# A change to a kernel

A Trainium2 kernel in raw Bass. Each change is traced through the code before it is run; then its result is given, and at the end why.

## The inputs

From the reference program:

~~~python
kernel_name = 'mk_seq_postln_d1_jaxref_r4_20a0b9'
_drawn_inputs = setup_inputs
def setup_inputs(seed: int=0):
    np.random.seed(seed)
    _w = jnp.asarray
    def _L0_attn_setup():
        import jax, jax.numpy as jnp
        import numpy as np
        HIDDEN = 512
        KEY = 512
        EPS = 1e-05
        key = jax.random.key(seed)
        k1, k2, k3 = jax.random.split(key, 3)
        B, S = (4, 512)
        x = jax.random.normal(k1, (B, S, HIDDEN), dtype=jnp.float32)
        bq = 1.0 / np.sqrt(HIDDEN)
        qkv = jax.random.uniform(k2, (HIDDEN, KEY * 3), minval=-bq, maxval=bq, dtype=jnp.float32)
        bo = 1.0 / np.sqrt(KEY)
        o_proj = jax.random.uniform(k3, (KEY, HIDDEN), minval=-bo, maxval=bo, dtype=jnp.float32)
        gamma = jnp.ones((HIDDEN,), dtype=jnp.float32)
        beta = jnp.zeros((HIDDEN,), dtype=jnp.float32)
        return {'x': x, 'qkv': qkv, 'o_proj': o_proj, 'gamma': gamma, 'beta': beta}
    _L0_attn_in = _L0_attn_setup()
    def _L0_ffn_setup():
        import jax, jax.numpy as jnp
        import numpy as np
        TOP_K = 2
        key = jax.random.key(seed)
        ks = jax.random.split(key, 5)
        B, S, D, INTER, E = (4, 512, 512, 512, 8)
        x = jax.random.normal(ks[0], (B, S, D), dtype=jnp.float32)
        w1 = jax.random.normal(ks[1], (INTER, D), dtype=jnp.float32) * (1.0 / np.sqrt(D))
        w3 = jax.random.normal(ks[2], (INTER, INTER), dtype=jnp.float32) * (1.0 / np.sqrt(INTER))
        w2 = jax.random.normal(ks[3], (D, INTER), dtype=jnp.float32) * (1.0 / np.sqrt(INTER))
        wr = jax.random.normal(ks[4], (E, D), dtype=jnp.float32) * (1.0 / np.sqrt(D))
        return {'x': x, 'w1': w1, 'w3': w3, 'w2': w2, 'wr': wr}
    _L0_ffn_in = _L0_ffn_setup()
    _d = {'L0_attn_x': _L0_attn_in['x'], 'L0_attn_qkv': _L0_attn_in['qkv'], 'L0_attn_o_proj': _L0_attn_in['o_proj'], 'L0_attn_gamma': _L0_attn_in['gamma'], 'L0_attn_beta': _L0_attn_in['beta'], 'L0_ffn_w1': _L0_ffn_in['w1'], 'L0_ffn_w3': _L0_ffn_in['w3'], 'L0_ffn_w2': _L0_ffn_in['w2'], 'L0_ffn_wr': _L0_ffn_in['wr']}
    _x0 = _d['L0_attn_x']
    _d['L0_attn_x'] = jax.random.normal(jax.random.fold_in(jax.random.key(seed), 1), (4, 2048, 512), dtype=_x0.dtype)
    del _x0
    return _d
def setup_inputs(seed=0):
    import zlib
    import numpy as np
    out = dict(_drawn_inputs(seed))
    spreads = {'L0_attn_gamma': (1.0, 0.6), 'L0_attn_beta': (0.0, 0.504)}
    factors = {'L0_attn_qkv': 3.067, 'L0_attn_o_proj': 2.912, 'L0_ffn_w1': 8.0, 'L0_ffn_wr': 8.0}
    for name, (base, spread) in spreads.items():
        noise = np.random.default_rng([zlib.crc32(name.encode()), seed]).standard_normal(out[name].shape)
        drawn = base * np.exp(spread * noise) if base else spread * noise
        out[name] = jnp.asarray(drawn.astype(out[name].dtype))
    for name, factor in factors.items():
        out[name] = (out[name] * factor).astype(out[name].dtype)
    return out
~~~

## The kernel

This version passes the check below. Parts that the changes do not touch are left out, as marked.

~~~python
from contextlib import ExitStack
import concourse.bass as bass
from concourse import mybir
from concourse.alu_op_type import AluOpType as ALU
F32 = mybir.dt.float32
F32R = mybir.dt.float32r
BF16 = mybir.dt.bfloat16
U32 = mybir.dt.uint32
ACT = mybir.ActivationFunctionType
AX = mybir.AxisListType
P = 128
D = 512
DC = D // P
EPS = 1e-5
MASKED = -3.0e38
E = 8
TOP_K = 2
DMA = 16
def attention_mlp(nc, x, wq_t, wk_t, wv_t, wo, gamma, beta, w1_t, w3_t, w2_t, wr_t, out):
    B, S = 4, x.shape[0] // 4
    TILES = S // P
    GROUP = 4
    GROUPS = TILES // GROUP
    SCALE = float(D) ** -0.5
# ... lines 25 to 28 left out
    SLOTS = 3
    def uses(slot, tiles=TILES):
        return len(range(slot, tiles, SLOTS))
    BEFORE = [sum(chunks(u) for u in range(t)) for t in range(TILES + 1)]
    CHUNKS = BEFORE[TILES]
    x1_scratch = nc.dram_tensor("x1_scratch", [B * S, D], F32, kind="Internal").ap()
    with ExitStack() as whole:
        def sb(name, shape, dt=F32, ctx=whole):
            return ctx.enter_context(nc.sbuf_tensor(name, shape, dt))
        def sem(name):
            return whole.enter_context(nc.semaphore(name))
        psum = whole.enter_context(nc.psum_tensor("psum", [P, 8, 512], F32))
# ... lines 41 to 45 left out
        gamma_sb = sb("gamma_sb", [P, DC])
        beta_sb = sb("beta_sb", [P, DC])
        stage01 = ExitStack()
        whole.enter_context(stage01)
        m_hi = sb("m_hi", [P, DC, D], F32R)
        m_lo = sb("m_lo", [P, DC, D], F32R)
        wvo_hi = sb("wvo_hi", [P, DC, D], F32R)
        wvo_lo = sb("wvo_lo", [P, DC, D], F32R)
        w1_hi, w1_lo, w3_hi, w3_lo = m_hi, m_lo, wvo_hi, wvo_lo
        xin = sb("xin", [P, 2, D])
        stats = sb("stats", [P, 2, 6])
# ... lines 57 to 76 stand in the diff
        rowmax4 = sb("rowmax4", [P, 4], F32, stage01)
        rowmax = sb("rowmax", [P, 1], F32, stage01)
        bias = sb("bias", [P, 2], F32, stage01)
# ... lines 80 to 85 stand in the diff
        XBANK = 7
        consts_memset = sem("consts_memset")
        consts_ready = sem("consts_ready")
        half_ready = sem("half_ready")
        affine_loaded = sem("affine_loaded")
        weights_loaded = [sem(f"weights_loaded{i}") for i in range(4)]
        weights_hi = sem("weights_hi")
        weights_split = sem("weights_split")
        fold_done = sem("fold_done")
        fold_hi = sem("fold_hi")
        fold_split = sem("fold_split")
# ... lines 97 to 102 stand in the diff
        g_hi_ready = sem("g_hi_ready")
        g_ready = sem("g_ready")
# ... lines 105 to 107 left out
        scores_ready = sem("scores_ready")
        bias_ready = sem("bias_ready")
        probs_ready = sem("probs_ready")
        probs_turned = sem("probs_turned")
        pt_hi_ready = sem("pt_hi_ready")
        pt_ready = sem("pt_ready")
        pv_done = sem("pv_done")
        res_loaded = [sem(f"res_loaded{i}") for i in range(SLOTS)]
# ... lines 116 to 118 left out
        x1_stored = [sem(f"x1_stored{i}") for i in range(SLOTS)]
        out_ready = sem("out_ready")
        out_stored = sem("out_stored")
# ... lines 122 to 126 left out
        XUNITS = 4
# ... lines 128 to 134 left out
        stage2 = ExitStack()
        whole.enter_context(stage2)
        x1_in = sb("x1_in", [P, 2, GROUP, D], F32, stage2)
        x1t_hi = sb("x1t_hi", [P, DC, GROUP * P], F32R, stage2)
        x1t_lo = sb("x1t_lo", [P, DC, GROUP * P], F32R, stage2)
        h1_hi = sb("h1_hi", [P, DC, GROUP * P], F32R, stage2)
# ... lines 141 to 150 stand in the diff
        lmax = sb("lmax", [P, GROUP], F32, stage2)
        shifted = sb("shifted", [P, GROUP, E], F32, stage2)
# ... lines 153 to 160 stand in the diff
        best_at_f = sb("best_at_f", [P, GROUP, 8], F32, stage2)
        chosen = sb("chosen", [P, TOP_K, GROUP, E], F32, stage2)
        picked = sb("picked", [P, GROUP, E], F32, stage2)
        kept = sb("kept", [P, GROUP, E], F32, stage2)
# ... lines 165 to 168 left out
        acc_sb = sb("acc_sb", [P, D], F32, stage2)
# ... lines 170 to 176 left out
        LOGIT = 4
        LOGIT_T = 5
        ACC = 7
        FINAL = 6
        fold_memset = sem("fold_memset")
# ... lines 182 to 194 left out
        x1t_hi_ready = sem("x1t_hi_ready")
        x1t_ready = sem("x1t_ready")
        h1_product = sem("h1_product")
        h1_hi_ready = sem("h1_hi_ready")
        h1_ready = sem("h1_ready")
        h2_product = sem("h2_product")
        h2_hi_ready = sem("h2_hi_ready")
        h2_ready = sem("h2_ready")
        logits_product = sem("logits_product")
        logits_copied = sem("logits_copied")
        logits_turned = sem("logits_turned")
# ... lines 206 to 212 left out
        acc_turned = sem("acc_turned")
# ... lines 214 to 216 left out
        rows_variance = sem("rows_variance")
# ... lines 218 to 223 stand in the diff
            o = psum[:, bank, 0:n]
            pe.matmul(o, ws, ms, start=first, stop=False, skip_group_check=True)
# ... lines 226 to 232 stand in the diff
            for s in start_at_one:
                sp.sem_inc(s, 1)
            for i, w in enumerate((wq_t, wk_t, wv_t, wo)):
                sp.dma_start(raw[i][:], w.rearrange("(c p) n -> p c n", p=P)).then_inc(weights_loaded[i], DMA)
                if i == 1:
                    sp.dma_start(gamma_sb[:], gamma).then_inc(affine_loaded, DMA)
                    sp.dma_start(beta_sb[:], beta).then_inc(affine_loaded, DMA)
            with sp.Fori(0, B) as b:
                def store_x1(t):
                    sp.wait_ge(x1_ready, b * TILES + t + 1)
                    sp.dma_start(x1_scratch[bass.ds(b * S + t * P, P), :], tok[:, t % SLOTS, :]).then_inc(x1_stored[t % SLOTS], DMA)
                def store_out(t):
                    sp.wait_ge(out_ready, b * TILES + t + 1)
                    sp.dma_start(out[bass.ds(b * S + t * P, P), :], outb[:]).then_inc(out_stored, DMA)
# ... lines 247 to 273 left out
        def _(pool):
# ... lines 275 to 278 left out
            for m in (ident, ident_bf):
                pool.affine_select(out=m[:], in_=m[:], compare_op=ALU.not_equal, fill=1.0, base=0,
                                   pattern=[[-1, P]], channel_multiplier=1).then_inc(consts_ready, 1)
            pool.affine_select(out=mask_bf[:], in_=mask_bf[:], compare_op=ALU.is_ge, fill=MASKED, base=0,
                               pattern=[[-1, P]], channel_multiplier=1).then_inc(consts_ready, 1)
            pool.memset(minus_half[:], -0.5).then_inc(half_ready, 1)
            pool.wait_ge(half_ready, 1)
            def inverse_root(b, n, a=0, z=2):
                pool.wait_ge(variance_ready, FIRST_NORMS + b * NORMS + n)
                pool.tensor_tensor(rstd[:, a:z], var_eps[:, a:z], minus_half[:, 0:z - a], ALU.pow).then_inc(rstd_ready, 1)
            def batch(b, last):
                n = 0
                for t in range(TILES):
                    if t % GROUP == 1 and t < TILES - GROUP:
                        n += 1
                        inverse_root(b, n)
# ... lines 295 to 307 stand in the diff
                inverse_root(0, n + 1 - FIRST_NORMS)
# ... lines 309 to 321 stand in the diff
            pool.memset(euler[:], 2.718281828459045).then_inc(euler_ready, 1)
# ... lines 323 to 326 left out
            pool.wait_ge(rows_variance, 1)
# ... lines 328 to 348 stand in the diff
                    if n // 2 + 1 < TILES // 2:
                        load_x(b, n // 2 + 1)
                    else:
# ... lines 352 to 363 stand in the diff
                    act.activation(g_hi[:, j, :], psum[:, j, :], ACT.Copy).then_inc(g_hi_ready, 1)
            def project_v(b, g):
                for j in range(GROUP):
                    act.wait_ge(v_projected, b * TILES + GROUP * g + j + 1)
                    act.activation(v_hi[:, GROUP * g + j, :], psum[:, turn_bank(v_use(g, j)), :], ACT.Copy).then_inc(v_hi_ready, 1)
            def exp(b, t, c):
                if c == 0:
                    act.wait_ge(bias_ready, b * TILES + t + 1)
                if t:
                    act.wait_ge(probs_turned, 1 + b * CHUNKS + min(BEFORE[t - 1] + c + 1, BEFORE[t]))
                w = width(t, c)
                act.activation(probs[:, 512 * c:512 * c + w], psum[:, c, 0:w], ACT.Exp, bias=bias[:, t % 2:t % 2 + 1],
                               scale=SCALE, accum_out=sums4[:, t % 2, c:c + 1]).then_inc(probs_ready, 1)
            def exp_first(b):
# ... lines 378 to 380 left out
                act.activation(probs[:, 0:w], psum[:, 0, 0:w], ACT.Exp, bias=bias[:, 0:1],
                               scale=SCALE, accum_out=sums4[:, 0, 0:1]).then_inc(probs_ready, 1)
# ... lines 383 to 396 left out
            def batch(b, last):
                for t in range(TILES):
# ... lines 399 to 438 left out
                    if last and t == TILES - 2:
                        act.wait_ge(scores_ready, B * CHUNKS)
                        for i in range(SLOTS):
                            act.wait_ge(x1_stored[i], 1 + uses(i, 2 * GROUP) * DMA)
                        for i in range(2):
# ... lines 444 to 451 stand in the diff
            with act.Fori(0, B - 1) as b:
                batch(b, False)
            batch(B - 1, True)
            def turn_x1(i, c):
                act.wait_ge(x1_turned, i * DC + c + 1)
                act.activation(x1t_hi[:, c, :], psum[:, c, :], ACT.Copy).then_inc(x1t_hi_ready, 1)
            def silu(bank, n, hi, done):
# ... lines 459 to 464 stand in the diff
                        act.wait_ge(h2_ready, 1 + i * 4)
# ... lines 466 to 473 stand in the diff
                for n in range(GROUP):
# ... lines 475 to 478 left out
                    if n < 2:
                        act.wait_ge(h1_ready, i * 4 + 3 + n)
# ... lines 481 to 490 left out
            act.activation(acc_sb[:], psum[:, ACC, :], ACT.Copy).then_inc(acc_copied, 1)
            for c in range(DC):
                act.wait_ge(acc_turned, c + 1)
                act.activation(acc_t[:, c, :], psum[:, c, 0:P], ACT.Copy).then_inc(acc_t_ready, 1)
        @block.vector
# ... lines 496 to 509 stand in the diff
            at_batch = [0]
# ... lines 511 to 528 left out
            def norm_x(b, pair):
                for s in range(2):
                    dve.wait_ge(x_loaded[s], b * (TILES // 2 * DMA) + (pair + 1) * DMA)
# ... lines 532 to 534 left out
                normalised(1, xin[:, 1, :], xin[:, 1, :]).then_inc(x_normed, 1)
# ... lines 536 to 544 stand in the diff
                    dve.tensor_tensor(g_lo[:, j, :], psum[:, j, :], g_hi[:, j, :], ALU.subtract).then_inc(g_ready, 1)
            def split_v(b, g, tiles=(0, GROUP)):
                for j in range(*tiles):
                    dve.wait_ge(v_hi_ready, b * TILES + GROUP * g + j + 1)
                    dve.tensor_tensor(v_lo[:, GROUP * g + j, :], psum[:, turn_bank(v_use(g, j)), :],
                                      v_hi[:, GROUP * g + j, :], ALU.subtract).then_inc(v_ready, 1)
            def split_probs(b, t, c):
                n, w = BEFORE[t] + c, width(t, c)
                dve.wait_ge(pt_hi_ready, b * CHUNKS + n + 1)
                dve.tensor_tensor(pt_lo[:, n % 2, 0:w], psum[:, turn_bank(turn_use(t, c)), 0:w],
                                  pt_hi[:, n % 2, 0:w], ALU.subtract).then_inc(pt_ready, 1)
            def chunk_max(b, t, c):
                dve.wait_ge(scores_ready, b * CHUNKS + BEFORE[t] + c + 1)
# ... lines 558 to 567 left out
            def residual(b, t):
                dve.wait_ge(pv_done, 1 + b * CHUNKS + BEFORE[t + 1])
                dve.wait_ge(res_doubled, b * TILES + t + 1)
                y = tok[:, t % SLOTS, :]
                dve.scalar_tensor_tensor(out=y, in0=psum[:, ATTN, :], scalar=rinv[:, t % 2:t % 2 + 1], in1=y,
                                         op0=ALU.mult, op1=ALU.add).then_inc(attn_read, 1)
            def behind_statistics(b, t):
                if t < TILES:
                    dve.wait_ge(attn_read, 1 + b * TILES + t + 1)
                if t:
                    dve.wait_ge(x1_ready, b * TILES + t)
                statistics(0 if t < TILES else 1, 2 if t else 1, lambda s: tok[:, (t - s) % SLOTS, :])
            def behind_apply(b, t):
                roots()
                if t < TILES:
                    y = tok[:, t % SLOTS, :]
                    normalised(0, y, y).then_inc(x1_ready, 1)
                if t:
                    dve.wait_ge(out_stored, 1 + b * (TILES * DMA) + (t - 1) * DMA)
                    normalised(1, outb[:], tok[:, (t - 1) % SLOTS, :]).then_inc(out_ready, 1)
# ... lines 588 to 592 left out
            def batch(b, last):
                at_batch[0] = b
                count[0], norms[0] = FIRST_OWN, FIRST_NORMS
                for t in range(TILES):
# ... lines 597 to 625 left out
                    if t:
                        behind_apply(b, t - 1)
                    if chunks(t) > 2:
# ... lines 629 to 634 stand in the diff
                        split_x(b, g + 1, 3)
                        split_g(b, g + 1)
                        split_v(b, g + 1)
                    if more and k == 0:
                        split_x(b, g + 1, 1)
                    if k == 3 and g + 2 < GROUPS:
                        norm_x(b, 2 * (g + 2))
                    if k == 3 and g + 2 == GROUPS and not last:
                        norm_x(b + 1, 0)
                    if t == TILES - 2 and not last:
                        norm_x(b + 1, 1)
# ... lines 646 to 684 stand in the diff
            split_v(0, 0)
            assert count[0] == FIRST_OWN and norms[0] == FIRST_NORMS
            with dve.Fori(0, B - 1) as b:
                batch(b, False)
            batch(B - 1, True)
            dve.wait_ge(iota_ready, 1)
            ROUTE = 14
            def group(i, last):
# ... lines 693 to 697 left out
                def spread(a):
                    return a.unsqueeze(2).to_broadcast([P, GROUP, E])
                def split_x1(c):
                    dve.wait_ge(x1t_hi_ready, (i + 1) * DC + c + 1)
                    dve.tensor_tensor(x1t_lo[:, c, :], psum[:, c, :], x1t_hi[:, c, :], ALU.subtract).then_inc(x1t_ready, 1)
# ... lines 703 to 718 stand in the diff
                mine(dve.tensor_tensor(route[:], expo[:], spread(erec[:]), ALU.mult))
# ... lines 720 to 724 left out
                for t in range(GROUP):
                    at = dve.max_index(best_at[:, t, :], best[:, t, :], route[:, t, :])
# ... lines 727 to 749 left out
            dve.wait_ge(rows_loaded, DMA)
            dve.wait_ge(rows_product, 1)
            done = NG * ROUTE
            dve.tensor_tensor(rows[:], rows[:], psum[0:E, FINAL, :], ALU.add).then_inc(rown, 1)
# ... lines 754 to 759 left out
            dve.wait_ge(rows_rstd, 1)
# ... lines 761 to 782 stand in the diff
                        at = 256 * k + P * tile
# ... lines 784 to 795 stand in the diff
            def project_v(b, g):
                for j in range(GROUP):
                    tile = GROUP * g + j
                    free_turn_bank(b, v_use(g, j))
                    at = slice(tile * P, (tile + 1) * P)
# ... lines 801 to 804 left out
            def free_turn_bank(b, n):
                n -= 2
                if n < 0:
                    pe.wait_ge(pt_ready, 1 + b * CHUNKS)
                    return
                for g in range(GROUPS):
                    if v_use(g, 0) <= n <= v_use(g, GROUP - 1):
                        pe.wait_ge(v_ready, b * TILES + GROUP * g + n - v_use(g, 0) + 1)
                        return
# ... lines 814 to 826 stand in the diff
                        pe.matmul(psum[:, c, w - P:w], ident_bf[:], mask_bf[:], start=False, stop=False, skip_group_check=True)
                last.then_inc(scores_ready, 1)
            def turn_probs(b, t, c):
                n = turn_use(t, c)
                pe.wait_ge(probs_ready, 1 + b * CHUNKS + BEFORE[t] + c + 1)
# ... lines 832 to 835 left out
                last.then_inc(probs_turned, 1)
            def attend(b, t, c):
# ... lines 838 to 844 left out
                for k in range(blocks):
                    at = slice(k * P, (k + 1) * P)
# ... lines 847 to 850 left out
            def batch(b, last):
                for t in range(TILES):
# ... lines 853 to 882 left out
                    if more and k == 0:
                        turn_x(b, g + 1, 1)
                    if more and k == 2:
                        project_g(b, g + 1)
# ... lines 887 to 894 stand in the diff
            with pe.Fori(0, B - 1) as b:
                batch(b, False)
            batch(B - 1, True)
            def turn_x1(i, c):
                for t in range(GROUP):
                    last = pe.transpose(psum[:, c, t * P:(t + 1) * P], slot_of(i)[:, t, c * P:(c + 1) * P], ident[:])
# ... lines 901 to 904 left out
            def gate(i, n, before=False):
                if n == 0:
                    pe.wait_ge(gates_ready, 2 * i + 2)
                pe.wait_ge(h2_ready, 1 + i * 4 + (0 if before else n + 1))
# ... lines 909 to 917 stand in the diff
                    for c in range(DC):
                        last = split_product(pe, n, w1_hi[:, c, cols], w1_lo[:, c, cols], x1t_hi[:, c, :], x1t_lo[:, c, :], c == 0, c == DC - 1)
# ... lines 920 to 947 stand in the diff
                        for c in (2, 3):
# ... lines 949 to 952 left out
            pe.wait_ge(x1_loaded[0], DMA)
            pe.wait_ge(probs_ready, 1 + B * CHUNKS)
# ... lines 955 to 966 left out
            def loads(i, parity_):
                return (NG // 2) * DMA
# ... lines 969 to 971 left out
            pe.drain().then_inc(acc_done, 1)
# ... lines 973 to 979 stand in the diff
                last = pe.matmul(psum[:, FINAL, :], acc_t[:, c, :], w2_sb[:, c, :], start=(c == 0), stop=(c == DC - 1))
# ... lines 981 to 1007 left out
~~~

## The check

Each version is built for the chip and then run in the instruction-level simulator with its race detector on. The run must end, and the outputs must be finite and agree with the reference within bounds. A version can fail by a data race, a semaphore race, a deadlock, NaN or inf, wrong values, a read of memory that it has not written, or a refusal by the build. The simulator fills memory that was never written with NaN and refuses most reads of bytes that still belong to an earlier tile.

## Change 1, to the kernel above

~~~diff
--- before.py
+++ after.py
@@ -57,20 +57,8 @@
         meanvar = sb("meanvar", [P, 2, 2])
         var_eps = sb("var_eps", [P, 2])
         rstd = sb("rstd", [P, 2])
-        setup = ExitStack()
-        raw = [sb(f"raw{i}", [P, DC, D], F32, setup) for i in range(4)]
-        raw_hi = [sb(f"raw_hi{i}", [P, DC, D], F32R, setup) for i in range(4)]
-        raw_lo = [sb(f"raw_lo{i}", [P, DC, D], F32R, setup) for i in range(4)]
-        setup.close()
         xt_hi = sb("xt_hi", [P, DC, S], F32R, stage01)
         xt_lo = sb("xt_lo", [P, DC, S], F32R, stage01)
-        v_hi = sb("v_hi", [P, TILES, D], F32R, stage01)
-        v_lo = sb("v_lo", [P, TILES, D], F32R, stage01)
-        g_hi = sb("g_hi", [P, DC, GROUP * P], F32R, stage01)
-        g_lo = sb("g_lo", [P, DC, GROUP * P], F32R, stage01)
-        probs = sb("probs", [P, S], F32, stage01)
-        pt_hi = sb("pt_hi", [P, 2, GROUP * P], F32R, stage01)
-        pt_lo = sb("pt_lo", [P, 2, GROUP * P], F32R, stage01)
         affine = sb("affine", [P, 512], F32, stage01)
         tok = sb("tok", [P, SLOTS, D], F32, stage01)
         outb = sb("outb", [P, D], F32, stage01)
@@ -80,6 +68,18 @@
         sums4 = sb("sums4", [P, 2, 4], F32, stage01)
         rowsum = sb("rowsum", [P, 1], F32, stage01)
         rinv = sb("rinv", [P, 2], F32, stage01)
+        setup = ExitStack()
+        raw = [sb(f"raw{i}", [P, DC, D], F32, setup) for i in range(4)]
+        raw_hi = [sb(f"raw_hi{i}", [P, DC, D], F32R, setup) for i in range(4)]
+        raw_lo = [sb(f"raw_lo{i}", [P, DC, D], F32R, setup) for i in range(4)]
+        setup.close()
+        v_hi = sb("v_hi", [P, TILES, D], F32R, stage01)
+        v_lo = sb("v_lo", [P, TILES, D], F32R, stage01)
+        g_hi = sb("g_hi", [P, DC, GROUP * P], F32R, stage01)
+        g_lo = sb("g_lo", [P, DC, GROUP * P], F32R, stage01)
+        probs = sb("probs", [P, S], F32, stage01)
+        pt_hi = sb("pt_hi", [P, 2, GROUP * P], F32R, stage01)
+        pt_lo = sb("pt_lo", [P, 2, GROUP * P], F32R, stage01)
         stage01.close()
         TURN0 = 4
         ATTN = 6
@@ -97,6 +97,7 @@
         x_loaded = [sem(f"x_loaded{i}") for i in range(2)]
         x_normed = sem("x_normed")
         x_turned = sem("x_turned")
+        affine_ready = sem("affine_ready")
         xt_hi_ready = sem("xt_hi_ready")
         xt_ready = sem("xt_ready")
         g_projected = sem("g_projected")
@@ -141,10 +142,13 @@
         h1_lo = sb("h1_lo", [P, DC, GROUP * P], F32R, stage2)
         wr_s = sb("wr_s", [P, DC, P], F32R, stage2)
         gates_s = sb("gates_s", [P, GROUP, P], F32R, stage2)
+        h2_hi = sb("h2_hi", [P, 2, D], F32R, stage2)
+        h2_lo = sb("h2_lo", [P, 2, D], F32R, stage2)
+        wr_raw = sb("wr_raw", [P, DC, E], F32, stage2)
+        behind = sb("behind", [P, 5 * D + 64], F32, stage2)
         act_f = sb("act_f", [P, 2, D], F32, stage2)
         logits_t = sb("logits_t", [P, GROUP * P], F32, stage2)
-        wr_raw = sb("wr_raw", [P, DC, E], F32, stage2)
-        fold = sb("fold", [P, P], F32, stage2)
+        fold_rows = sb("fold_rows", [P, P], F32, stage2)
         expert_f = sb("expert_f", [P, GROUP, E], F32, stage2)
         euler = sb("euler", [P, GROUP, E], F32, stage2)
         logits = sb("logits", [P, GROUP, E], F32, stage2)
@@ -153,8 +157,6 @@
         expo = sb("expo", [P, GROUP, E], F32, stage2)
         esum = sb("esum", [P, GROUP], F32, stage2)
         erec = sb("erec", [P, GROUP], F32, stage2)
-        h2_hi = sb("h2_hi", [P, 2, D], F32R, stage2)
-        h2_lo = sb("h2_lo", [P, 2, D], F32R, stage2)
         route = sb("route", [P, GROUP, E], F32, stage2)
         best = sb("best", [P, GROUP, 8], F32, stage2)
         best_at = sb("best_at", [P, GROUP, 8], U32, stage2)
@@ -218,6 +220,8 @@
         rows_rstd = sem("rows_rstd")
         rows_ready = sem("rows_ready")
         rows_stored = sem("rows_stored")
+        def fold_bank(n):
+            return n if n < 7 else 0
         def h2_bank(n):
             return (n + 2) % 4
         def split_product(pe, bank, ws, w_lo, ms, m_lo_, first, last, n=512):
@@ -226,7 +230,7 @@
             pe.matmul(o, w_lo, ms, start=False, stop=False, skip_group_check=True)
             return pe.matmul(o, ws, m_lo_, start=False, stop=last, skip_group_check=True)
         block = whole.enter_context(nc.Block())
-        start_at_one = [*x1_stored, out_stored, xt_ready, xt_hi_ready, probs_turned, pv_done, probs_ready, pt_ready,
+        start_at_one = [*x1_stored, out_stored, xt_ready, affine_ready, probs_turned, pv_done, probs_ready, pt_ready,
                         attn_read, h2_ready, h1_hi_ready, h2_hi_ready, logits_copied]
         @block.sync
         def _(sp):
@@ -295,13 +299,16 @@
                     if t:
                         n += 1
                         inverse_root(b, n, 0, 2 if t > 1 else 1)
-                    if (t % GROUP == 3 and t < TILES - 1 and not (last and t > TILES - 2 * GROUP)) or (t >= TILES - 2 and not last):
+                    if (t % GROUP == 3 and t < TILES - 1 and not (last and t > TILES - 2 * GROUP)) or (t == TILES - 2 and not last):
                         n += 1
                         inverse_root(b, n)
                     slot = t % SLOTS
                     pool.wait_ge(res_loaded[slot], b * (uses(slot) * DMA) + (t // SLOTS + 1) * DMA)
                     pool.tensor_tensor(tok[:, slot, :], tok[:, slot, :], tok[:, slot, :], ALU.add).then_inc(res_doubled, 1)
                 inverse_root(b, n + 1)
+                if not last:
+                    n += 1
+                    inverse_root(b, n + 1)
                 inverse_root(b, n + 2, 1, 2)
                 assert last or n + 2 == NORMS
             for n in range(FIRST_NORMS):
@@ -309,13 +316,13 @@
             with pool.Fori(0, B - 1) as b:
                 batch(b, False)
             batch(B - 1, True)
-            pool.wait_ge(scores_ready, B * CHUNKS)
-            pool.memset(fold[:], 0.0).then_inc(fold_memset, 1)
+            pool.wait_ge(pv_done, 1 + B * CHUNKS)
+            pool.memset(fold_rows[:], 0.0).then_inc(fold_memset, 1)
             pool.wait_ge(fold_memset, 1)
-            pool.affine_select(out=fold[:], in_=fold[:], compare_op=ALU.not_equal, fill=1.0, base=0,
+            pool.affine_select(out=fold_rows[:], in_=fold_rows[:], compare_op=ALU.not_equal, fill=1.0, base=0,
                                pattern=[[-1, P]], channel_multiplier=1).then_inc(fold_memset, 1)
             pool.wait_ge(fold_memset, 2)
-            pool.affine_select(out=fold[:], in_=fold[:], compare_op=ALU.not_equal, fill=1.0, base=-E,
+            pool.affine_select(out=fold_rows[:], in_=fold_rows[:], compare_op=ALU.not_equal, fill=1.0, base=-E,
                                pattern=[[-1, P]], channel_multiplier=1).then_inc(fold_ready, 1)
             pool.iota(expert_f[:], pattern=[[0, GROUP], [1, E]], base=0, channel_multiplier=0,
                       allow_small_or_imprecise_dtypes=True).then_inc(iota_ready, 1)
@@ -328,21 +335,20 @@
             pool.tensor_tensor(rrstd[:], rvar_eps[:], minus_half[0:E, 0:1], ALU.pow).then_inc(rows_rstd, 1)
         @block.scalar
         def _(act):
-            for i in range(4):
-                act.wait_ge(weights_loaded[i], DMA)
+            def weights_to_hi(pair):
                 for c in range(DC):
-                    act.activation(raw_hi[i][:, c, :], raw[i][:, c, :], ACT.Copy).then_inc(weights_hi, 1)
-            for n in range(2 * DC):
-                hi = m_hi if n < DC else wvo_hi
-                act.wait_ge(fold_done, n + 1)
-                act.activation(hi[:, n % DC, :], psum[:, n, :], ACT.Copy).then_inc(fold_hi, 1)
-            act.wait_ge(affine_loaded, 2 * DMA)
+                    for i in (2 * pair, 2 * pair + 1):
+                        act.wait_ge(weights_loaded[i], DMA)
+                        act.activation(raw_hi[i][:, c, :], raw[i][:, c, :], ACT.Copy).then_inc(weights_hi, 1)
+            def fold_to_hi(pair):
+                for n in range(pair * DC, (pair + 1) * DC):
+                    act.wait_ge(fold_done, n + 1)
+                    act.activation((m_hi, wvo_hi)[pair][:, n % DC, :], psum[:, fold_bank(n), :], ACT.Copy).then_inc(fold_hi, 1)
             def load_x(b, pair):
                 for slot in range(2):
                     act.dma_start(xin[:, slot, :], x[bass.ds(b * S + (2 * pair + slot) * P, P), :]).then_inc(x_loaded[slot], DMA)
             def turn_x(b, g, u, more=True):
                 n = g * XUNITS + u
-                at = (GROUP * g + 2 * (u // 2)) * P
                 act.wait_ge(xt_ready, 1 + b * (GROUPS * XUNITS) + n)
                 act.wait_ge(x_turned, b * (GROUPS * XUNITS) + n + 1)
                 if u % 2 == 1 and more:
@@ -352,12 +358,9 @@
                         load_x(b + 1, 0)
                 for k in range(2):
                     c = 2 * (u % 2) + k
-                    src = psum[:, XBANK, 256 * k:256 * (k + 1)]
-                    act.activation(affine[:, 256 * k:256 * (k + 1)], src, ACT.Identity,
-                                   bias=beta_sb[:, c:c + 1], scale=gamma_sb[:, c:c + 1])
-                    last = act.activation(xt_hi[:, c, at:at + 256], src, ACT.Identity,
-                                          bias=beta_sb[:, c:c + 1], scale=gamma_sb[:, c:c + 1])
-                last.then_inc(xt_hi_ready, 1)
+                    last = act.activation(affine[:, 256 * k:256 * (k + 1)], psum[:, XBANK, 256 * k:256 * (k + 1)],
+                                          ACT.Identity, bias=beta_sb[:, c:c + 1], scale=gamma_sb[:, c:c + 1])
+                last.then_inc(affine_ready, 1)
             def project_g(b, g):
                 for j in range(DC):
                     act.wait_ge(g_projected, b * (GROUPS * DC) + g * DC + j + 1)
@@ -444,8 +447,15 @@
                             act.dma_start(x1_in[:, i], x1_scratch[i * 512:(i + 1) * 512, :].rearrange("(t p) d -> p t d", p=P)).then_inc(x1_loaded[i], DMA)
                         act.dma_start(wr_raw[:], wr_t.rearrange("(c p) n -> p c n", p=P)).then_inc(wr_loaded, DMA)
             load_x(0, 0)
-            for u in range(XUNITS):
-                turn_x(0, 0, u)
+            weights_to_hi(0)
+            act.wait_ge(affine_loaded, 2 * DMA)
+            turn_x(0, 0, 0)
+            turn_x(0, 0, 1)
+            weights_to_hi(1)
+            fold_to_hi(0)
+            turn_x(0, 0, 2)
+            turn_x(0, 0, 3)
+            fold_to_hi(1)
             project_g(0, 0)
             exp(0, 0, 0)
             project_v(0, 0)
@@ -459,6 +469,8 @@
                 act.activation(act_f[:, n % 2, :], psum[:, bank, :], ACT.Silu)
                 act.activation(hi, psum[:, bank, :], ACT.Silu).then_inc(done, 1)
             def group(i, last):
+                act.wait_ge(logits_product, i + 1)
+                act.activation(logits_t[:], psum[:, LOGIT, :], ACT.Copy).then_inc(logits_copied, 1)
                 for n in range(DC):
                     act.wait_ge(h1_product, i * 4 + n + 1)
                     if n < 2:
@@ -466,8 +478,6 @@
                     else:
                         act.wait_ge(h1_ready, i * 4 + n - 1)
                     silu(n, n, h1_hi[:, n, :], h1_hi_ready)
-                act.wait_ge(logits_product, i + 1)
-                act.activation(logits_t[:], psum[:, LOGIT, :], ACT.Copy).then_inc(logits_copied, 1)
                 if not last:
                     turn_x1(i + 1, 0)
                     turn_x1(i + 1, 1)
@@ -496,14 +506,17 @@
         def _(dve):
             def carry_wait():
                 dve.memset(unused[:], 0.0)
-            for i in range(4):
+            def weights_to_lo(pair):
                 for c in range(DC):
-                    dve.wait_ge(weights_hi, i * DC + c + 1)
-                    dve.tensor_tensor(raw_lo[i][:, c, :], raw[i][:, c, :], raw_hi[i][:, c, :], ALU.subtract).then_inc(weights_split, 1)
-            for n in range(2 * DC):
-                hi, lo = (m_hi, m_lo) if n < DC else (wvo_hi, wvo_lo)
-                dve.wait_ge(fold_hi, n + 1)
-                dve.tensor_tensor(lo[:, n % DC, :], psum[:, n, :], hi[:, n % DC, :], ALU.subtract).then_inc(fold_split, 1)
+                    for k in range(2):
+                        i = 2 * pair + k
+                        dve.wait_ge(weights_hi, pair * 2 * DC + 2 * c + k + 1)
+                        dve.tensor_tensor(raw_lo[i][:, c, :], raw[i][:, c, :], raw_hi[i][:, c, :], ALU.subtract).then_inc(weights_split, 1)
+            def fold_to_lo(pair):
+                hi, lo = ((m_hi, m_lo), (wvo_hi, wvo_lo))[pair]
+                for n in range(pair * DC, (pair + 1) * DC):
+                    dve.wait_ge(fold_hi, n + 1)
+                    dve.tensor_tensor(lo[:, n % DC, :], psum[:, fold_bank(n), :], hi[:, n % DC, :], ALU.subtract).then_inc(fold_split, 1)
             FIRST_OWN = 2 * FIRST_NORMS + 1
             OWN = 2 * NORMS + TILES * 3 + (TILES - GROUP)
             count, norms = [0], [0]
@@ -536,9 +549,13 @@
             def split_x(b, g, u):
                 at = (GROUP * g + 2 * (u // 2)) * P
                 c = 2 * (u % 2)
-                dve.wait_ge(xt_hi_ready, 1 + b * (GROUPS * XUNITS) + g * XUNITS + u + 1)
-                dve.tensor_tensor(xt_lo[:, c:c + 2, at:at + 256], affine[:].rearrange("p (k n) -> p k n", k=2),
-                                  xt_hi[:, c:c + 2, at:at + 256], ALU.subtract).then_inc(xt_ready, 1)
+                n = b * (GROUPS * XUNITS) + g * XUNITS + u + 1
+                value = affine[:].rearrange("p (k n) -> p k n", k=2)
+                dve.wait_ge(affine_ready, 1 + n)
+                dve.tensor_copy(xt_hi[:, c:c + 2, at:at + 256], value).then_inc(xt_hi_ready, 1)
+                dve.wait_ge(xt_hi_ready, n)
+                dve.tensor_tensor(xt_lo[:, c:c + 2, at:at + 256], value, xt_hi[:, c:c + 2, at:at + 256],
+                                  ALU.subtract).then_inc(xt_ready, 1)
             def split_g(b, g):
                 for j in range(DC):
                     dve.wait_ge(g_hi_ready, b * (GROUPS * DC) + g * DC + j + 1)
@@ -629,6 +646,8 @@
                         split_probs(b, t, 2)
                     if t == TILES - 1 and not last:
                         split_g(b + 1, 0)
+                    if t == TILES - 1 and last:
+                        start_stage2()
                     if chunks(t) > 3:
                         split_probs(b, t, 3)
                     if more and k == 2:
@@ -646,39 +665,50 @@
                     first = TILES - 1 - GROUP
                     if last and first <= t < TILES - 1:
                         split_w13(2 * (t - first))
-                if not last:
+                if last:
+                    residual(b, TILES - 1)
+                    split_first_x1()
+                    behind_statistics(b, TILES - 1)
+                    behind_apply(b, TILES - 1)
+                else:
                     row_bias(b + 1, 0)
-                    split_v(b + 1, 0, (0, 2))
+                    residual(b, TILES - 1)
+                    behind_statistics(b, TILES - 1)
+                    split_v(b + 1, 0, (0, 1))
+                    behind_apply(b, TILES - 1)
+                    split_v(b + 1, 0, (1, 2))
                     norm_x(b + 1, 2)
-                residual(b, TILES - 1)
-                if last:
-                    start_stage2()
-                else:
-                    split_v(b + 1, 0, (2, GROUP))
-                behind_statistics(b, TILES - 1)
-                behind_apply(b, TILES - 1)
+                    split_v(b + 1, 0, (2, 3))
                 behind_statistics(b, TILES)
                 behind_apply(b, TILES)
+                if not last:
+                    split_v(b + 1, 0, (3, 4))
                 assert last or (count[0] == FIRST_OWN + OWN and norms[0] == FIRST_NORMS + NORMS)
             def start_stage2():
+                dve.wait_ge(scores_ready, B * CHUNKS)
                 dve.memset(wr_s[:].bitcast(F32), 0.0).then_inc(zeros_ready, 1)
                 dve.memset(gates_s[:].bitcast(F32), 0.0).then_inc(zeros_ready, 1)
                 dve.memset(h2_hi[:].bitcast(F32), 0.0).then_inc(zeros_ready, 1)
                 dve.memset(h2_lo[:].bitcast(F32), 0.0).then_inc(zeros_ready, 1)
                 dve.wait_ge(zeros_ready, 4)
-                for c in range(DC):
-                    dve.wait_ge(x1t_hi_ready, c + 1)
-                    dve.tensor_tensor(x1t_lo[:, c, :], psum[:, c, :], x1t_hi[:, c, :], ALU.subtract).then_inc(x1t_ready, 1)
                 dve.wait_ge(wr_loaded, DMA)
                 dve.tensor_copy(wr_s[:, :, 0:E], wr_raw[:]).then_inc(wr_hi, 1)
                 dve.wait_ge(wr_hi, 1)
                 dve.tensor_tensor(wr_s[:, :, E:2 * E], wr_raw[:], wr_s[:, :, 0:E], ALU.subtract).then_inc(wr_split, 1)
+            def split_first_x1():
+                for c in range(DC):
+                    dve.wait_ge(x1t_hi_ready, c + 1)
+                    dve.tensor_tensor(x1t_lo[:, c, :], psum[:, c, :], x1t_hi[:, c, :], ALU.subtract).then_inc(x1t_ready, 1)
             norm_x(0, 0)
+            weights_to_lo(0)
             split_x(0, 0, 0)
             split_x(0, 0, 1)
+            weights_to_lo(1)
             norm_x(0, 1)
+            fold_to_lo(0)
             split_x(0, 0, 2)
             split_x(0, 0, 3)
+            fold_to_lo(1)
             split_g(0, 0)
             row_bias(0, 0)
             norm_x(0, 2)
@@ -703,16 +733,19 @@
                 def split_h2(n):
                     dve.wait_ge(h2_hi_ready, 1 + i * 4 + n + 1)
                     dve.tensor_tensor(h2_lo[:, n % 2, :], act_f[:, n % 2, :], h2_hi[:, n % 2, :], ALU.subtract).then_inc(h2_ready, 1)
-                for n in range(DC):
+                def split_h1(n):
                     dve.wait_ge(h1_hi_ready, 1 + i * 4 + n + 1)
                     dve.tensor_tensor(h1_lo[:, n, :], act_f[:, n % 2, :], h1_hi[:, n, :], ALU.subtract).then_inc(h1_ready, 1)
-                if not last:
-                    split_x1(0)
-                    split_x1(1)
+                split_h1(0)
                 dve.wait_ge(logits_turned, i + 1)
                 mine(dve.tensor_copy(logits[:], psum[:, LOGIT_T, 0:GROUP * E].rearrange("p (t e) -> p t e", e=E)))
                 mine(dve.tensor_reduce(lmax[:], logits[:], AX.X, ALU.max))
                 dve.tensor_tensor(shifted[:], logits[:], spread(lmax[:]), ALU.subtract).then_inc(logits_shifted, 1)
+                for n in range(1, DC):
+                    split_h1(n)
+                if not last:
+                    split_x1(0)
+                    split_x1(1)
                 dve.wait_ge(exp_ready, i + 1)
                 mine(dve.tensor_reduce(esum[:], expo[:], AX.X, ALU.add))
                 mine(dve.reciprocal(erec[:], esum[:]))
@@ -761,22 +794,21 @@
             dve.tensor_scalar(rows_out[:], rows[:], rmeanvar[:, 0:1], rrstd[:], ALU.subtract, ALU.mult).then_inc(rows_ready, 1)
         @block.tensor
         def _(pe):
-            for n in range(2 * DC):
-                a, w = (0, 1) if n < DC else (2, 3)
-                if n % DC == 0:
-                    pe.wait_ge(weights_split, (w + 1) * DC)
-                rows_at = slice(n % DC * P, (n % DC + 1) * P)
-                for c in range(DC):
-                    last = split_product(pe, n, raw_hi[a][:, c, rows_at], raw_lo[a][:, c, rows_at],
-                                         raw_hi[w][:, c, :], raw_lo[w][:, c, :], c == 0, c == DC - 1)
-                last.then_inc(fold_done, 1)
-            pe.wait_ge(fold_split, 2 * DC)
-            pe.wait_ge(consts_ready, 3)
+            def fold_weights(pair, chunks_):
+                a, w = 2 * pair, 2 * pair + 1
+                for c in chunks_:
+                    pe.wait_ge(weights_split, pair * 2 * DC + 2 * c + 2)
+                    for n in range(DC):
+                        rows_at = slice(n * P, (n + 1) * P)
+                        last = split_product(pe, fold_bank(pair * DC + n), raw_hi[a][:, c, rows_at], raw_lo[a][:, c, rows_at],
+                                             raw_hi[w][:, c, :], raw_lo[w][:, c, :], c == 0, c == DC - 1)
+                        if c == DC - 1:
+                            last.then_inc(fold_done, 1)
             def turn_x(b, g, u):
                 n = g * XUNITS + u
                 if u % 2 == 0:
                     pe.wait_ge(x_normed, b * (TILES // 2) + n // 2 + 1)
-                pe.wait_ge(xt_hi_ready, 1 + b * (GROUPS * XUNITS) + n)
+                pe.wait_ge(affine_ready, 1 + b * (GROUPS * XUNITS) + n)
                 for k in range(2):
                     c = 2 * (u % 2) + k
                     for tile in range(2):
@@ -784,12 +816,13 @@
                         last = pe.transpose(psum[:, XBANK, at:at + P], xin[:, tile, c * P:(c + 1) * P], ident[:])
                 last.then_inc(x_turned, 1)
             def project_g(b, g):
-                pe.wait_ge(xt_ready, 1 + b * (GROUPS * XUNITS) + (g + 1) * XUNITS)
                 pe.wait_ge(probs_ready, 1 + b * CHUNKS + BEFORE[GROUP * g])
                 at = slice(GROUP * g * P, GROUP * (g + 1) * P)
                 for j in range(DC):
                     cols = slice(j * P, (j + 1) * P)
                     for c in range(DC):
+                        if j == 0 and c % 2 == 0:
+                            pe.wait_ge(xt_ready, 1 + b * (GROUPS * XUNITS) + g * XUNITS + 3 + c // 2)
                         last = split_product(pe, j, m_hi[:, c, cols], m_lo[:, c, cols],
                                              xt_hi[:, c, at], xt_lo[:, c, at], c == 0, c == DC - 1)
                     last.then_inc(g_projected, 1)
@@ -814,13 +847,13 @@
                 before = sum(GROUP for g in range(GROUPS) if v_use(g, 0) < n)
                 pe.wait_ge(pt_ready, 1 + b * CHUNKS + n - before + 1)
             def score(b, t, c):
-                if c == 0:
-                    pe.wait_ge(g_ready, b * (GROUPS * DC) + (t // GROUP + 1) * DC)
                 pe.wait_ge(probs_ready, 1 + b * CHUNKS + (min(BEFORE[t - 1] + c + 1, BEFORE[t]) if t else 0))
                 w = width(t, c)
                 q = slice(t % GROUP * P, (t % GROUP + 1) * P)
                 keys = slice(512 * c, 512 * c + w)
                 for k in range(DC):
+                    if c == 0 and t % GROUP == 0:
+                        pe.wait_ge(g_ready, b * (GROUPS * DC) + (t // GROUP) * DC + k + 1)
                     last = split_product(pe, c, g_hi[:, k, q], g_lo[:, k, q], xt_hi[:, k, keys], xt_lo[:, k, keys],
                                          k == 0, k == DC - 1, w)
                     if k == 0 and c == chunks(t) - 1:
@@ -887,8 +920,16 @@
                         project_v(b, g + 1)
                 if not last:
                     project_v(b + 1, 0)
-            for u in range(XUNITS):
-                turn_x(0, 0, u)
+            pe.wait_ge(consts_ready, 3)
+            turn_x(0, 0, 0)
+            turn_x(0, 0, 1)
+            fold_weights(0, range(DC))
+            turn_x(0, 0, 2)
+            pe.wait_ge(fold_split, 1)
+            fold_weights(1, range(2))
+            turn_x(0, 0, 3)
+            fold_weights(1, range(2, DC))
+            pe.wait_ge(fold_split, 2 * DC)
             project_g(0, 0)
             score(0, 0, 0)
             project_v(0, 0)
@@ -909,9 +950,13 @@
                 pe.matmul(psum[:, ACC, :], gates_s[:, n, :], h2_hi[:, n % 2, :], start=False, stop=False, skip_group_check=True)
                 pe.matmul(psum[:, ACC, :], gates_s[:, n, :], h2_lo[:, n % 2, :], start=False, stop=False, skip_group_check=True).then_inc(gated, 1)
             def group(i, last_group, parity):
+                pe.wait_ge(logits_copied, 1 + i)
+                for c in range(DC):
+                    pe.wait_ge(x1t_ready, i * DC + c + 1)
+                    pe.matmul(psum[:, LOGIT, :], wr_s[:, c, :], x1t_hi[:, c, :], start=(c == 0), stop=False)
+                    last = pe.matmul(psum[:, LOGIT, :], wr_s[:, c, :], x1t_lo[:, c, :], start=False, stop=(c == DC - 1))
+                last.then_inc(logits_product, 1)
                 for n in range(DC):
-                    if n == 0:
-                        pe.wait_ge(x1t_ready, (i + 1) * DC)
                     if n < 2:
                         pe.wait_ge(h2_hi_ready, 1 + i * 4 - 1 + n)
                     cols = slice(n * P, (n + 1) * P)
@@ -920,28 +965,25 @@
                     last.then_inc(h1_product, 1)
                     if n == 0:
                         gate(i, 3, before=True)
-                pe.wait_ge(logits_copied, 1 + i)
-                for c in range(DC):
-                    pe.matmul(psum[:, LOGIT, :], wr_s[:, c, :], x1t_hi[:, c, :], start=(c == 0), stop=False)
-                    last = pe.matmul(psum[:, LOGIT, :], wr_s[:, c, :], x1t_lo[:, c, :], start=False, stop=(c == DC - 1))
-                last.then_inc(logits_product, 1)
+                        pe.wait_ge(logits_copied, 1 + i + 1)
+                        for t in range(GROUP):
+                            last = pe.matmul(psum[:, LOGIT_T, t * E:(t + 1) * E], logits_t[:, t * P:(t + 1) * P], fold_rows[:, 0:E], start=True, stop=True)
+                        last.then_inc(logits_turned, 1)
                 if not last_group:
                     slot[0] = 1 - parity
                     pe.wait_ge(x1_loaded[slot[0]], loads(i, parity))
                     for c in range(2):
                         pe.wait_ge(h1_hi_ready, 1 + i * 4 + c + 1)
                         turn_x1(i + 1, c)
-                pe.wait_ge(logits_copied, 1 + i + 1)
-                for t in range(GROUP):
-                    last = pe.matmul(psum[:, LOGIT_T, t * E:(t + 1) * E], logits_t[:, t * P:(t + 1) * P], fold[:, 0:E], start=True, stop=True)
-                last.then_inc(logits_turned, 1)
                 for n in range(GROUP):
                     if n == 0:
-                        pe.wait_ge(h1_ready, (i + 1) * 4)
+                        pe.wait_ge(h1_hi_ready, 1 + i * 4 + 3)
                     if n == 2 and not last_group:
                         pe.wait_ge(x1t_ready, (i + 1) * DC + 2)
                     at = slice(n * P, (n + 1) * P)
                     for c in range(DC):
+                        if n == 0:
+                            pe.wait_ge(h1_ready, i * 4 + c + 1)
                         last = split_product(pe, h2_bank(n), h1_hi[:, c, at], h1_lo[:, c, at], w3_hi[:, c, :], w3_lo[:, c, :], c == 0, c == DC - 1)
                     last.then_inc(h2_product, 1)
                     if n == 2 and not last_group:
@@ -973,7 +1015,7 @@
             pe.wait_ge(acc_copied, 1)
             pe.wait_ge(h2_hi_ready, 1 + NG * 4)
             for c in range(DC):
-                pe.matmul(psum[:, c, 0:P], acc_sb[:, c * P:(c + 1) * P], fold[:], start=True, stop=True).then_inc(acc_turned, 1)
+                pe.matmul(psum[:, c, 0:P], acc_sb[:, c * P:(c + 1) * P], fold_rows[:], start=True, stop=True).then_inc(acc_turned, 1)
             pe.wait_ge(w2_loaded, DMA)
             for c in range(DC):
                 pe.wait_ge(acc_t_ready, c + 1)
~~~

### Trace

1. The diff, in order.
- SBUF order: `setup` (`raw`, `raw_hi`, `raw_lo`) now sits after `xt_hi`, `xt_lo`, `affine`, `tok`, `outb` and the small row tensors. `v_*`, `g_*`, `probs` and `pt_*` follow it and share its bytes.
- New semaphore `affine_ready`, which replaces `xt_hi_ready` in `start_at_one`.
- Stage 2: `h2_hi`, `h2_lo`, `wr_raw` move forward, a spacer `behind` is added, then `act_f`, `logits_t`, `fold_rows`.
- `fold_bank` maps n = 7 to bank 0.
- Pool: the order of inverse roots at the batch end; the `fold_rows` memset now waits on `pv_done`.
- ACT: weights and folds are interleaved with `turn_x`; `turn_x` writes only `affine`; logits are copied first in `group`.
- DVE: interleaved startup, `split_x` writes `xt_hi`, `start_stage2` moves earlier, `split_first_x1` is new, the tail is reordered.
- PE: `fold_weights` by chunk, finer waits in `project_g`, `score` and h2, logits before h1.

2. Setup space. S = 2048, TILES = 16. `setup` is 12 x 8192 = 98304 bytes. The tensors behind it are 32768 + 32768 + 8192 + 8192 + 8192 + 4096 + 4096 = 98304. They are equal, so the peak does not grow beyond stage01's old sum.

3. Does a tensor on the raw bytes get written while a fold still reads them? The first are `g_hi` (ACT after `g_projected`) and later `probs` and `v_hi`. PE reaches `project_g(0, 0)` only past `pe.wait_ge(fold_split, 2 * DC)`, which follows every fold product. `xt_*` no longer touch raw bytes, and `affine` and `tok` do not either. Ordered.

4. Startup chain, values. PE turns units 0 and 1, waiting for `affine_ready` 1 and 2. ACT unit 1 needs `xt_ready` 2, which DVE gives in `split_x(0,0,0)` after `weights_to_lo(0)`; that needs `weights_hi` 1..8, all issued by ACT before its unit 0. `weights_to_lo(1)` needs 9..16, issued after ACT unit 1. PE unit 2 needs `x_normed` 2, from `norm_x(0, 1)`. ACT `fold_to_hi(0)` needs `fold_done` 4, before PE's unit 2. PE unit 3 needs `affine_ready` 4, given by ACT unit 2. No cycle.

5. Fold banks. Pair 1 uses banks 4, 5, 6, 0. Bank 0 was last read for n = 0; `pe.wait_ge(fold_split, 1)` covers that. Bank 7 stays with the turns. Pair 1 is read back through the same `fold_bank(n)`. `xt_hi` to `xt_lo` on DVE has its own wait on `xt_hi_ready` n, counted from zero, and that semaphore was taken out of `start_at_one`. Consistent.

6. `project_g` for g = 0 waits `xt_ready` 4 at c = 0 and 5 at c = 2: units 0 and 2 fill chunks 0 and 1, units 1 and 3 fill chunks 2 and 3. Units complete in order, so 4 covers units 0..2 and 5 covers unit 3. `score` waits for `g_ready` k + 1 at the first tile of a group; the later tiles inherit it by PE order.

7. Pool norms. For a non-last batch DVE does the statistics for tile 15, then `norm_x(b + 1, 2)`, then the final behind pass. Pool gives n + 1, a full root, then the 1:2 root. The order matches.

8. Stage 2 offsets, measured from the base where `stage01` began with `xt_hi`. `x1_in` is 2*4*512*4 = 16384, `x1t_hi` and `x1t_lo` reach 32768, `h1_hi` and `h1_lo` reach 49152, `wr_s` 51200, `gates_s` 53248, `h2_hi` 57344, `h2_lo` 61440, `wr_raw` 61568. `behind` takes (5*512 + 64)*4 = 10496 bytes and ends at 72064. `act_f` is 72064..76160.
Stage 1: `xt_hi` and `xt_lo` end at 65536, `affine` at 67584, `tok` at 73728 (slot 2 is 71680..73728), `outb` at 75776, then the small tensors.

9. So the spacer's size equals affine + tok + outb + 256 bytes, yet it starts 3968 bytes before `affine`. `act_f[:, 0]` (72064..74112) covers most of `tok` slot 2 and the first 384 bytes of `outb`; `act_f[:, 1]` covers the rest of `outb` and `bias`, `sums4`, `rinv`. Lines 122 to 134 are only partly printed; a further allocation there could shift stage 2, and none is shown. Padding of the small tensors changes tens of bytes only.

10. Are those stage 1 bytes dead when ACT first writes `act_f`? Last batch, DVE: `residual(b, 15)`, `split_first_x1()` (x1t_ready 1..4), then `behind_statistics(b, 15)` reading `tok` slots 0 and 14 % 3 = 2, `behind_apply(b, 15)` writing `outb` from slot 2, then the pass for tile 15, writing `outb` again. SP reads `outb` by DMA after each `out_ready`.

11. ACT, group 0: waits `logits_product` 1, copies, waits `h1_product` 1 and `h2_ready` 1 (initial value), then `act.activation(act_f[:, n % 2, :], ..., ACT.Silu)`. PE gives `h1_product` after `x1t_ready` 1..4, `logits_copied` 1 (initial) and `h2_hi_ready` 0. None of these is raised by DVE after `split_first_x1`, by Pool's last roots or by `out_stored`. Could the gate in PE bring an order? `gate(i, 3, before=True)` comes after the n = 0 product and asks only `h2_ready` 1. The printed ACT waits at `t == TILES - 2` concern `x1_stored` for eight tiles. Nothing printed orders the silu write behind the last uses of `tok` slot 2 and `outb`. The engines have separate streams, joined only by semaphores, as the Trainium skill's architecture overview says.

12. The same question for the other early stage 2 writes. The memsets of `wr_s`, `gates_s`, `h2_*` lie in 49152..61440, inside `xt_lo`; `dve.wait_ge(scores_ready, B * CHUNKS)` closes them. `wr_raw` also lies in `xt_lo`, and its load follows the same value on ACT. `logits_t` (76160..78208) and `fold_rows` lie in `v_hi`; the first is written after products queued behind `attend` on PE, the second after `pv_done` 1 + B*CHUNKS. Both are ordered. Only `act_f` is exposed.

13. PSUM in group 0. The logits product waits for every `x1t_ready` chunk before the h1 products reuse banks 0..3. `split_h1(0)` before `logits_turned` needs only ACT's first silu, and PE turns the logits after h1 n = 0. No cycle there. The h2 product takes `h1_hi_ready` 4 and `h1_ready` chunk by chunk; its banks' silu reads are covered by those counts.

14. Weighing: setup, folds and counters trace clean. The misplaced spacer leaves `act_f` on bytes that DVE and the output DMA still use in the last two tiles, with no order. The detector should report this ahead of any damage to values. Residual doubt is an unprinted allocation or wait. Forecast: a data race between the first silu writes and the tail's accesses to `tok` and `outb`.

Verdict before the run: it fails with a data race (chance of passing: 17 in 100).

### Result

The version failed with a data race.

~~~text
RaceCondition: Single-core race (core 0)
WRITE(act_f) without proper synchronization with prior op READ(outb) that updates out_stored to 1025, but this WRITE only waited on out_stored >= 993. The prior op is SDMA packets on HWDGE queue of SP (qSPDynamicHW) engines 0,1,2,3,4,5,6,7,8,9,10,11,12,13,14,15 (#197 on engine 0).
Prior Instruction I-329 :  SP DMACopy wait:S[out_ready]>=R[SP_tmp_322] out=[dt.float32@out_dram_set:R[SP_tmp_313][[512, 128], [1, 512]], R64[SP_bcreg1_lo:SP_bcreg1_hi]] in=[dt.float32@outb_set:[[512, 128], [1, 512]], R64[SP_bcreg1_lo:SP_bcreg1_hi]] queue=qSPDynamicHW mode=Copy oob_is_err=True cce_op=AluOpType.bypass single_packet=False ant_dge_precooked=True  update:S[out_stored]+=16
Current Instruction I-1727 : ACT Activation wait:S[h2_ready]>=R[Activation_tmp_1723] out=[dt.float32@act_f_set:[[1024, 128], [1, 512]]] in=[dt.float32@psum_set:[[4096, 128], [1, 512]], 0, 1, 0] func=ActivationFunctionType.Silu 
~~~

## Trying a fix

Step 11 found it, on step 9's offsets: I-1727 is the silu into `act_f[:, 0]`, and I-329 is SP's last store out of `outb`, whose end is `out_stored` 1025 against 993 waited for. `behind` must also span the 3968 bytes before `affine`.

~~~diff
--- before.py
+++ after.py
@@ -146,5 +146,5 @@
         h2_lo = sb("h2_lo", [P, 2, D], F32R, stage2)
         wr_raw = sb("wr_raw", [P, DC, E], F32, stage2)
-        behind = sb("behind", [P, 5 * D + 64], F32, stage2)
+        behind = sb("behind", [P, 7 * D + 64], F32, stage2)
         act_f = sb("act_f", [P, 2, D], F32, stage2)
         logits_t = sb("logits_t", [P, GROUP * P], F32, stage2)
~~~

The spacer grows to 14592 bytes and ends at 76160, past `outb` and the small row tensors, which end by about 75968. `act_f` then lies wholly in `v_hi`, whose PE reads precede `h1_product`. Later stage 2 tensors move up 4096 bytes, still likely inside `v_hi` or `v_lo`, and stage 2 stays well below the peak of stage 1. The remaining risk is a left-out early load, or a second race behind this one. Chance of passing: 84 in 100.

The patched version passed the check.

The run confirms that moving `act_f` past `outb` removes the reported race and that no second one hid behind it in the simulator; the patched version was not run on a chip. The patch cures the fault and adds no wait, so no overlap of the tail with stage 2 is lost. It costs 4096 more bytes of spacer. The forecast's left-out early loads were a guess; the run shows no fault from them.

## Why change 1 failed

The deciding rule, from code and message, is that a write to reused bytes needs an order behind the last reads and writes of their earlier tenant. The Trainium skill's architecture overview says engines run in parallel and meet only through semaphores, so on a chip activations could reach `out` in place of stored rows. Not run. Before the change, `act_f` followed `gates_s`, at 53248..57344 inside `xt_lo`, dead once scoring ended.

The trace in hindsight. The trace's forecast was right about `outb`. Steps 8 and 9 decided it with the offsets, and steps 10 and 11 with the missing order.

The result settles step 9's doubt about an unprinted allocation: the overlap with `outb` is real. Step 11 rested on printed waits only; the message shows some order behind store 62, by a path not derived there, yet not behind the last two. The overlap with `tok` slot 2 and the small row tensors is not named by the message. The patched version's spacer moves `act_f` past all of them.

To carry over. When a change moves a tensor over memory reused from an earlier stage, by a spacer or by the order of allocations, add up the bytes of both layouts from the same base. Then, for each overlapped buffer, find the order, by semaphore waits or by one engine's own queue where that is enough, that puts the new write behind the buffer's last reads and writes, DMA stores included.
